# A change to a kernel

A Trainium2 kernel in raw Bass. Each change is traced through the code before it is run; then its result is given, and at the end why.

## The inputs

From the reference program:

~~~python
kernel_name = 'mk_early_fusion_d1_tok_img768_r4_7822e2'
~~~

The reference program's inputs, by name, type and shape:

~~~text
x: float32 [32, 3, 224, 224]
txt: float32 [32, 128, 192]
L0_tok_W_lin: float32 [192, 768]
L0_tok_b_lin: float32 [192]
L0_tok_cls_token: float32 [1, 192]
L0_attn_qkv_w: float32 [3, 192, 192]
L0_attn_c_proj_w: float32 [192, 192]
L0_ffn_shared_gate: float32 [192, 384]
L0_ffn_shared_up: float32 [192, 384]
L0_ffn_shared_down: float32 [384, 192]
L0_ffn_routed_gate: float32 [3, 192, 384]
L0_ffn_routed_up: float32 [3, 192, 384]
L0_ffn_routed_down: float32 [3, 384, 192]
L0_ffn_router_w: float32 [192, 3]
L0_ffn_routing_bias: float32 [3]
~~~

## The kernel

This version passes the check below. Parts that the changes do not touch are left out, as marked.

~~~python
from contextlib import ExitStack
import concourse.bass as bass
from concourse import mybir
F32 = mybir.dt.float32
F32R = mybir.dt.float32r
I32 = mybir.dt.int32
ALU = mybir.AluOpType
ACT = mybir.ActivationFunctionType
AX_X = mybir.AxisListType.X
BATCH, CHANNELS, IMAGE = 32, 3, 224
GRID = 14
PATCH = IMAGE // GRID
PATCH_DIM = CHANNELS * PATCH * PATCH
PATCHES = GRID * GRID
TXT, DIM = 128, 192
HEADS, HEAD_DIM = 12, 16
EXPERTS, INNER = 3, 384
FFNS = EXPERTS + 1
TOKENS = 1 + PATCHES + TXT
LN_EPS, RMS_EPS, ATTN_SCALE = 1e-5, 1.1920928955078125e-07, 0.12
RSQRT_MAGIC = 0x5F3759DF
RSQRT_STEPS = 11
P = 128
H = 64
KT = PATCH_DIM // P
TILES = 3
SEEN = 1 + PATCHES
# ... lines 28 to 31 left out
COLS = 2 * P + COLS2
COLS1 = COLS - P
TILE_AT = [0, P, 2 * P]
TILE_COLS = [P, P, COLS2]
QK = 2 * DIM
REST = DIM - P
WIDE = DIM + REST
BLOCKS = DIM // H
PAIRS = HEADS // 2
GROUP = 4
GROUPS = HEADS // GROUP
SLOT = 32
HALF_V = DIM // 2
QV = DIM + HALF_V
P_LAST = COLS
P_MID = COLS + COLS2
P_COLS = P_MID + COLS1
W_QKV, W_PROJ = 0, 3 * DIM
W_ROWS = 4 * DIM
R_COLS = EXPERTS + EXPERTS % 2
CHUNKS = INNER // P
UNITS = FFNS * CHUNKS
SUMS = 2 * FFNS
SPLIT_AT = [0, 4, 8, 10, 11, 12]
QKV_BANK = [6, 0, 2]
N2_BANK = [3, 0, 1]
VALUE_BANK = [2, 3, 0]
KEEP_BANK = [6, 7, 2, 5]
XT_BANK, YT_BANK, EMBED_BANK, ROUTER_BANK, ROUTE_BANK, PROJ_BANK = 6, 4, 2, 0, 1, 0
SPLIT_PARTS = len(SPLIT_AT) - 1
class Signal:
    def __init__(self, sem, per_batch):
        self.sem, self.per_batch = sem, per_batch
    def at(self, batch, count):
        return self.per_batch * batch + count
def later(batch):
    return not (isinstance(batch, int) and batch == 0)
def build(nc, xp, txt, w_tok, bias, cls, w_a, w_b, w_ffn, w_route, w_down, b_router, rot_cos, rot_sin,
          mask, identity, out):
    with ExitStack() as ctx:
        def sb(name, shape, dt=F32):
            return ctx.enter_context(nc.sbuf_tensor(name, shape, dt))
        def signal(name, per_batch):
            return Signal(ctx.enter_context(nc.semaphore(name)), per_batch)
        def f32(view):
            return view.bitcast(F32)
        ident = sb("ident", [P, P])
        ident_r = sb("ident_r", [P, P], F32R)
        bias_rows = sb("bias_rows", [P, 2, DIM])
        router_bias = sb("router_bias", [R_COLS, 1])
        cos_t = sb("cos_t", [P, TILES, 2 * HEAD_DIM])
        sin_t = sb("sin_t", [P, TILES, HEAD_DIM])
# ... lines 84 to 89 left out
        wf = sb("wf", [P, UNITS, BLOCKS, 2, P], F32R)
        wr = sb("wr", [P, BLOCKS, R_COLS], F32R)
        w_down_s = sb("w_down_s", [P, UNITS, DIM])
        x_s = sb("x_s", [P, KT, SEEN])
# ... lines 94 to 96 left out
        rstd = sb("rstd", [P, 4, TILES])
        rows = sb("rows", [P, TILES, BLOCKS, 2, H])
        xt = sb("xt", [P, 4, COLS], F32R)
        rms = sb("rms", [P, 4, TILES * 2 * HEADS])
        rotated = sb("rotated", [P, TILES * 2 * HEADS, HEAD_DIM])
# ... lines 102 to 105 left out
        residual = sb("residual", [P, TILES, DIM])
        qt = sb("qt", [P, PAIRS, COLS], F32R)
        kt = sb("kt", [P, PAIRS, COLS], F32R)
        probs = sb("probs", [P, HEADS, P_COLS])
        y_cols = sb("y_cols", [P, GROUPS, COLS])
        y_wide = sb("y_wide", [P, TILES, WIDE])
        row_sum = sb("row_sum", [P, TILES, HEADS])
        h1 = sb("h1", [P, TILES, DIM])
        stats2 = sb("stats2", [P, TILES, 6])
        mean_var2 = sb("mean_var2", [P, TILES, 2])
        rstd2 = sb("rstd2", [P, 4, TILES])
        xt2 = sb("xt2", [P, BLOCKS, 2, COLS], F32R)
        route_e = sb("route_e", [P, COLS])
        route = sb("route", [P, 8, TILES, EXPERTS])
        tanh_g = sb("tanh_g", [P, 2, COLS])
        gated = sb("gated", [P, 2, COLS])
        ht = sb("ht", [P, UNITS, COLS])
        o = sb("o", [P, TILES, DIM])
        squares = sb("squares", [P, TILES * QK])
        wide = rows[:].rearrange("p t b a d -> p t (b a d)")[:, :, 0:WIDE]
        ps = ctx.enter_context(nc.psum_tensor("ps", [P, 8, 512], F32))
        GATE, UP = (2, 4, 6), (3, 5, 7)
        s_const = ctx.enter_context(nc.semaphore("constants_loaded"))
        s_tok = ctx.enter_context(nc.semaphore("embed_weights_loaded"))
        s_rows = ctx.enter_context(nc.semaphore("raw_rows_loaded"))
        s_ffn = [ctx.enter_context(nc.semaphore(f"raw_ffn_{j}_loaded")) for j in range(SPLIT_PARTS)]
        s_down = ctx.enter_context(nc.semaphore("raw_down_loaded"))
        s_rows_split = ctx.enter_context(nc.semaphore("rows_split"))
        s_ffn_split = ctx.enter_context(nc.semaphore("ffn_split"))
        s_clear = ctx.enter_context(nc.semaphore("buffers_cleared"))
        s_power = ctx.enter_context(nc.semaphore("power_kept"))
        s_halve = ctx.enter_context(nc.semaphore("down_halved"))
# ... lines 138 to 167 left out
        xt2_hi = signal("xt2_hi", BLOCKS)
        route_exp = signal("route_exp", 1)
# ... lines 170 to 180 left out
        kt_kept = signal("kt_kept", GROUPS)
# ... lines 182 to 188 left out
        xt2_lo = signal("xt2_lo", BLOCKS)
        route_seen = signal("route_seen", 1)
# ... lines 191 to 197 left out
        pick_chain = signal("pick_chain", 7)
        def shaped(view, dims, offset=0):
            return bass.AP(view.tensor, view.offset + offset, [list(view.ap[0]), *dims])
        def accumulator(e, t):
            return ps[0:TILE_COLS[t], (6 if e == 1 else 4) + t // 2, (t % 2) * DIM:(t % 2 + 1) * DIM]
        def split_part(split, high):
            s = 0 if high == (split is q_split) else 1
            return shaped(split[:], [[4 * HEAD_DIM, TILES * PAIRS], [4, HEAD_DIM], [1, 2]], 2 * s)
        def rotated_part(a):
            return shaped(rotated[:], [[2 * HEAD_DIM, TILES * PAIRS], [2, HEAD_DIM], [1, 2]],
                          a * TILES * DIM)
        def qkv_part(t, at, width):
            return ps[:, QKV_BANK[t]:QKV_BANK[t] + 2, at:at + width]
# ... lines 211 to 217 left out
        def turns(engine, turn, last=BATCH - 2):
            with engine.Fori(2, last) as i:
                turn(i, True, True, True, True)
            for i in range(last, BATCH + 1):
                turn(i, i + 2 < BATCH, i + 1 < BATCH, i < BATCH, True)
        def first_turns(turn):
            turn(-1, True, True, False, False)
            turn(0, True, True, True, False)
            turn(1, True, True, True, True)
        @block.sync
        def _(sp):
# ... lines 229 to 247 left out
            def double_rows(m, kept):
                done = qk_doubled[m].sem
                sp.dma_start(f32(qt[1 - kept:P:2, m, :]), f32(qt[kept:P:2, m, :])).then_inc(done, 16)
                sp.dma_start(f32(kt[1 - kept:P:4, m, :]), f32(kt[kept + 2:P:4, m, :])).then_inc(done, 16)
                sp.dma_start(f32(kt[3 - kept:P:4, m, :]), f32(kt[kept:P:4, m, :])).then_inc(done, 16)
            def turn(i, E, L, A, F):
                b0, b1, b2, b3 = i + 2, i + 1, i, i - 1
                if L:
                    if A:
                        sp.wait_ge(h1_ready.sem, h1_ready.at(b2, 1))
                    sp.wait_ge(h0_ready.sem, h0_ready.at(b1, 2))
                    sp.wait_ge(txt_loaded.sem, txt_loaded.at(b1, 32))
# ... lines 260 to 268 left out
                if L:
                    for g in range(GROUPS):
                        sp.wait_ge(qt_kept.sem, qt_kept.at(b1, g + 1))
                        sp.wait_ge(kt_kept.sem, kt_kept.at(b1, g + 1))
                        double_rows(2 * g, 0)
                        double_rows(2 * g + 1, 1)
                if F:
                    sp.wait_ge(summed.sem, summed.at(b3, SUMS))
                    sp.dma_start(out[b3, 0:2 * P, :].rearrange("(t p) d -> p t d", p=P), o[:, 0:2, :]).then_inc(stored.sem, 16)
                    sp.dma_start(out[b3, 2 * P:TOKENS, :], o[0:REAL2, 2, :]).then_inc(stored.sem, 16)
            sp.wait_ge(embedded.sem, embedded.at(0, 1))
            sp.dma_start(x_s[:], xp[1]).then_inc(x_loaded.sem, 16)
# ... lines 281 to 284 left out
        def _(pe):
            def mm(dst, lhs, rhs, first, last):
                return nc.tensor.matmul(dst, lhs, rhs, start=first, stop=last)
            def turned(dst, src, n):
                return nc.tensor.transpose(dst, src, ident[0:n, 0:n])
            def tile_cols(t):
                return slice(TILE_AT[t], TILE_AT[t] + TILE_COLS[t])
            def split_by_rows(dst, act_t, cols, w0, w1):
                w = slice(w0, w1)
                dst = dst[0:cols.stop - cols.start]
                mm(dst, act_t[:, 0, cols], wa_hi[:, w], True, False)
                mm(dst, act_t[:, 0, cols], wa_lo[:, w], False, False)
                mm(dst, act_t[:, 1, cols], wa_hi[:, w], False, False)
                mm(dst, act_t[:, 2, cols], wb[:, w], False, False)
                return mm(dst, act_t[:, 3, cols], wb[:, w], False, True)
            def turn_wide(half, wide, bank, done):
                for t in range(TILES):
                    n = TILE_COLS[t]
                    last = turned(ps[:, bank + half, tile_cols(t)], wide[0:n, t, half * P:half * P + P], n)
                last.then_inc(done.sem, 1)
            def embed(b):
                pe.wait_ge(x_loaded.sem, x_loaded.at(b, 16))
                for t, n in enumerate((P, SEEN1)):
                    for j in range(KT):
                        last = mm(ps[0:n, EMBED_BANK, t * DIM:(t + 1) * DIM], x_s[:, j, t * P:t * P + n],
                                  w_tok_s[:, j, :], j == 0, j == KT - 1)
                last.then_inc(embedded.sem, 1)
            def unit(k, b, L, A):
                if k == 0:
                    pe.wait_ge(xt2_hi.sem, xt2_hi.at(b, BLOCKS))
                    pe.wait_ge(xt2_lo.sem, xt2_lo.at(b, BLOCKS))
                    if L:
                        pe.wait_ge(h0_ready.sem, h0_ready.at(b + 2, 2))
                    if A:
                        pe.wait_ge(qt_kept.sem, qt_kept.at(b + 1, 2))
                elif k == 1:
                    if later(b):
                        pe.wait_ge(summed.sem, summed.at(b - 1, SUMS))
                elif k == 2:
                    if A:
                        pe.wait_ge(qt_kept.sem, qt_kept.at(b + 1, GROUPS))
                        pe.wait_ge(kt_kept.sem, kt_kept.at(b + 1, GROUPS))
                else:
                    pe.wait_ge(h_ready.sem, h_ready.at(b, k - 2))
                for j in range(BLOCKS):
                    for w, x in ((0, 0), (0, 1), (1, 0)):
                        first, last = j + w + x == 0, j == BLOCKS - 1 and w == 1
                        mm(ps[:, GATE[k % 3], 0:COLS], wf[0:H, k, j, w, :], xt2[0:H, j, x, :], first, last)
                        done = mm(ps[:, UP[k % 3], 0:COLS], wf[H:P, k, j, w, :], xt2[H:P, j, x, :], first, last)
                done.then_inc(unit_done.sem, 1)
            def score(n, b, F):
                p = n // 2
                if n:
                    pe.wait_ge(exp_done.sem, exp_done.at(b, n))
                elif F:
                    pe.wait_ge(route_seen.sem, route_seen.at(b - 1, 1))
                if n % 2 == 0:
                    pe.wait_ge(qk_doubled[p].sem, qk_doubled[p].at(b, 48))
                for j in range(2):
                    r = slice(H * j, H * j + H)
                    if n % 2 == 0:
                        mm(ps[:, j, 0:COLS], kt[r, p, 0:P], qt[r, p, :], True, True)
                    else:
                        last = mm(ps[:, j, 0:COLS1], kt[r, p, P:2 * P], qt[r, p, P:COLS], True, True)
                if n % 2 == 0:
                    for j in range(2):
                        r = slice(H * j, H * j + H)
                        last = mm(ps[0:COLS2, j, P_LAST:P_MID], kt[r, p, tile_cols(2)], qt[r, p, tile_cols(2)], True, True)
                last.then_inc(score_done.sem, 1)
            def value(g, b, F):
                if g == 0:
                    pe.wait_ge(v_kept.sem, v_kept.at(b, TILES))
                    if F:
                        pe.wait_ge(h_ready.sem, h_ready.at(b - 1, UNITS - 2))
                elif g == 2:
                    pe.wait_ge(exp_done.sem, exp_done.at(b, 2 * PAIRS))
                pe.wait_ge(masked.sem, masked.at(b, 4 * g + 4))
# ... lines 362 to 369 left out
            def norm1_turn(b, F):
                pe.wait_ge(n1_applied.sem, n1_applied.at(b, 1))
                if F:
                    pe.wait_ge(h_ready.sem, h_ready.at(b - 2, UNITS))
                for half in range(2):
                    turn_wide(half, wide, XT_BANK, n1_turned)
            def y_to_rows(b):
                pe.wait_ge(y_kept.sem, y_kept.at(b, GROUPS))
                for t in range(TILES):
                    n = TILE_COLS[t]
                    for g in range(GROUPS):
                        last = turned(ps[0:n, t, g * P:(g + 1) * P], y_cols[:, g, tile_cols(t)], P)
                last.then_inc(y_turned.sem, 1)
            def project_qkv(t, b, A):
                if t == 0:
                    pe.wait_ge(xt_hi.sem, xt_hi.at(b, 2))
                    pe.wait_ge(xt_lo.sem, xt_lo.at(b, 2))
                    if A:
                        pe.wait_ge(y_ready.sem, y_ready.at(b - 1, 1))
                split_by_rows(ps[:, QKV_BANK[t], 0:QV], xt, tile_cols(t), W_QKV, W_QKV + QV)
                split_by_rows(ps[:, QKV_BANK[t] + 1, 0:QV], xt, tile_cols(t), W_QKV + QV,
                              W_QKV + 2 * QV).then_inc(qkv_done.sem, 1)
            def y_to_cols(b, F):
                pe.wait_ge(y_ready.sem, y_ready.at(b, 1))
                if F:
                    pe.wait_ge(summed.sem, summed.at(b - 1, 2))
                for half in range(2):
                    turn_wide(half, y_wide, YT_BANK, yt_turned)
            def project_y(b):
                pe.wait_ge(yt_hi.sem, yt_hi.at(b, 2))
                pe.wait_ge(yt_lo.sem, yt_lo.at(b, 2))
                for t in range(TILES):
                    last = split_by_rows(ps[:, PROJ_BANK + t // 2, (t % 2) * DIM:(t % 2 + 1) * DIM], xt, tile_cols(t),
                                         W_PROJ, W_PROJ + DIM)
                    if t:
                        last.then_inc(proj_done.sem, 1)
            def norm2_turn(b):
                pe.wait_ge(n2_applied.sem, n2_applied.at(b, 1))
                for j in range(BLOCKS):
                    for t in range(TILES):
                        n = TILE_COLS[t]
                        x = rows[0:n, t, j].rearrange("p a d -> p (a d)")
                        last = turned(ps[:, N2_BANK[j], tile_cols(t)], x, n)
                    last.then_inc(n2_turned.sem, 1)
            def qk_turn(n, b, E):
                g, bank = n // 2, KEEP_BANK[n % 4]
                if n < 2:
                    pe.wait_ge(qk_lo.sem, qk_lo.at(b, n + 1))
                elif n == 2:
                    if E:
                        pe.wait_ge(h0_ready.sem, h0_ready.at(b + 1, 2))
                elif n == 4:
                    pe.wait_ge(qt_kept.sem, qt_kept.at(b, 1))
                elif n == 5:
                    pe.wait_ge(kt_kept.sem, kt_kept.at(b, 1))
                for t in range(TILES):
                    c, at = TILE_COLS[t], t * PAIRS + 2 * g
                    x = (q_split, k_split)[n % 2][0:c, at:at + 2].rearrange("p h d s b -> p (h d s b)")
                    last = nc.tensor.transpose(ps[:, bank, tile_cols(t)].bitcast(F32R), x, ident_r[0:c, 0:c])
                last.then_inc(qk_turned.sem, 1)
            def router(b):
                pe.wait_ge(xt2_hi.sem, xt2_hi.at(b, BLOCKS))
                pe.wait_ge(xt2_lo.sem, xt2_lo.at(b, BLOCKS))
                for j in range(BLOCKS):
                    for x in range(2):
                        last = mm(ps[0:R_COLS, ROUTER_BANK, 0:COLS], wr[:, j, :], xt2[:, j, x, :],
                                  j + x == 0, j + x == BLOCKS)
                last.then_inc(router_done.sem, 1)
            def route_turn(b):
                pe.wait_ge(route_exp.sem, route_exp.at(b, 1))
                for t in range(TILES):
                    n = TILE_COLS[t]
                    last = turned(ps[0:n, ROUTE_BANK, t * P:(t + 1) * P], route_e[:, tile_cols(t)], P)
                last.then_inc(route_turned.sem, 1)
            def down(e, t, b):
                if t == 0 and e == 0:
                    pe.wait_ge(h_ready.sem, h_ready.at(b, UNITS))
                for c in range(CHUNKS):
                    last = mm(accumulator(e, t), ht[:, CHUNKS * e + c, tile_cols(t)], w_down_s[:, CHUNKS * e + c, :],
                              c == 0, c == CHUNKS - 1)
                if t:
                    last.then_inc(down_done.sem, 1)
            def turn(i, E, L, A, F):
                b0, b1, b2, b3 = i + 2, i + 1, i, i - 1
                for k in range(UNITS):
                    if F:
                        unit(k, b3, L, A)
                    if A:
                        score(k, b2, F)
                if A:
                    for g in range(GROUPS):
                        value(g, b2, F)
                if F:
                    down(0, 0, b3)
                if A:
                    y_to_rows(b2)
                if L:
                    norm1_turn(b1, F)
                if F:
                    down(0, 1, b3)
                    down(0, 2, b3)
                if L:
                    for t in range(TILES):
                        project_qkv(t, b1, A)
                if A:
                    y_to_cols(b2, F)
                if F and L:
                    pe.wait_ge(squared.sem, squared.at(b1, 1))
                if F:
                    for t in range(TILES):
                        down(1, t, b3)
                if A and L:
                    pe.wait_ge(squared.sem, squared.at(b1, 2))
                if A:
                    project_y(b2)
                if F:
                    pe.wait_ge(summed.sem, summed.at(b3, 2))
                    for t in range(TILES):
                        down(2, t, b3)
                if L:
                    pe.wait_ge(squared.sem, squared.at(b1, 3))
                if E:
                    embed(b0)
                if A:
                    norm2_turn(b2)
                if F:
                    pe.wait_ge(summed.sem, summed.at(b3, 6))
                    down(3, 0, b3)
                    down(3, 1, b3)
                if L:
                    if F:
                        pe.wait_ge(summed.sem, summed.at(b3, 4))
                    for n in range(2 * GROUPS):
                        qk_turn(n, b1, E)
                if A:
                    router(b2)
                if F:
                    if L:
                        pe.wait_ge(kt_kept.sem, kt_kept.at(b1, 2))
                    down(3, 2, b3)
                if A:
                    route_turn(b2)
            pe.wait_ge(s_clear, 2)
            pe.wait_ge(s_tok, 16)
            embed(0)
            pe.wait_ge(s_const, 16 * 8)
            pe.wait_ge(s_rows_split, 6)
            pe.wait_ge(s_halve, 1)
            turn(-1, True, True, False, False)
            turn(0, True, True, True, False)
            pe.wait_ge(s_ffn_split, 2 * SPLIT_PARTS)
            pe.wait_ge(s_halve, 2)
            turn(1, True, True, True, True)
            turns(pe, turn)
        @block.scalar
        def _(act):
            def copy(dst, src):
                return nc.scalar.activation(dst, src, ACT.Copy)
            def scaled(dst, src, coef, t):
                return nc.scalar.activation(dst, src, ACT.Identity, bias=coef[:, 3, t:t + 1], scale=coef[:, 0, t:t + 1])
            def tanh(k, b):
                act.wait_ge(unit_done.sem, unit_done.at(b, k + 1))
                if k >= 2:
                    act.wait_ge(gate_used.sem, gate_used.at(b, k - 1))
                nc.scalar.activation(tanh_g[:, k % 2, :], ps[:, GATE[k % 3], 0:COLS], ACT.Tanh,
                                     scale=0.5).then_inc(tanh_done.sem, 1)
            def exp(n, b):
                p = 2 * (n // 2)
                act.wait_ge(score_done.sem, score_done.at(b, n + 1))
                if n % 2 == 0:
                    dst, src = probs[:, p:p + 2, 0:P_MID], ps[:, 0:2, 0:P_MID]
                else:
                    dst, src = probs[:, p:p + 2, P_MID:P_COLS], ps[:, 0:2, 0:COLS1]
                nc.scalar.activation(dst, src, ACT.Exp, scale=ATTN_SCALE).then_inc(exp_done.sem, 1)
            def keep_high(h, dst, bank, turned, b, done):
                act.wait_ge(turned.sem, turned.at(b, h + 1))
                copy(dst, ps[:, bank, 0:COLS]).then_inc(done.sem, 1)
            def turn(i, E, L, A, F):
                b0, b1, b2, b3 = i + 2, i + 1, i, i - 1
# ... lines 549 to 563 left out
                if A:
                    for g in range(GROUPS):
                        act.wait_ge(value_done.sem, value_done.at(b2, g + 1))
                        copy(y_cols[:, g, :], ps[:, VALUE_BANK[g], 0:COLS]).then_inc(y_kept.sem, 1)
                if L:
                    for h in range(2):
                        keep_high(h, xt[:, 2 * h, :], XT_BANK + h, n1_turned, b1, xt_hi)
                    for t in range(TILES):
                        act.wait_ge(qkv_done.sem, qkv_done.at(b1, t + 1))
                        raw_qk = shaped(rotated[:], [[TILES * DIM, 2], [1, DIM]], t * DIM)
                        copy(raw_qk, qkv_part(t, 0, DIM)).then_inc(qk_kept.sem, 1)
                        copy(v_ones[:, :, t, :, 0:HEAD_DIM],
                             qkv_part(t, DIM, HALF_V).rearrange("p a (h d) -> p a h d", d=HEAD_DIM)).then_inc(v_kept.sem, 1)
                        sq = shaped(squares[:], [[TILES * DIM, 2], [1, DIM]], t * DIM)
                        nc.scalar.activation(sq, qkv_part(t, 0, DIM), ACT.Square,
                                             scale=HEAD_DIM ** -0.5).then_inc(squared.sem, 1)
                if A:
                    for h in range(2):
                        keep_high(h, xt[:, 2 * h, :], YT_BANK + h, yt_turned, b2, yt_hi)
                    act.wait_ge(n2_ready.sem, n2_ready.at(b2, 1))
                    for t in range(TILES):
                        twice = shaped(h1[:], [[H, BLOCKS], [0, 2], [1, H]], t * DIM)
                        last = scaled(rows[:, t], twice, rstd2, t)
                    last.then_inc(n2_applied.sem, 1)
                if L:
                    for a, split in enumerate((q_split, k_split)):
                        act.wait_ge(rot_ready.sem, rot_ready.at(b1, a + 1))
                        copy(split_part(split, True), rotated_part(a)).then_inc(qk_hi.sem, 1)
                if A:
                    for j in range(BLOCKS):
                        keep_high(j, xt2[:, j, 0, :], N2_BANK[j], n2_turned, b2, xt2_hi)
                if L:
                    for g in range(GROUPS):
                        act.wait_ge(qk_turned.sem, qk_turned.at(b1, 2 * g + 1))
                        twice = shaped(ps[:], [[0, 2], [1, COLS]], KEEP_BANK[2 * g % 4] * 512)
                        copy(qt[:, 2 * g:2 * g + 2, :], twice).then_inc(qt_kept.sem, 1)
                if A:
                    act.wait_ge(router_done.sem, router_done.at(b2, 1))
                    nc.scalar.activation(route_e[0:R_COLS, :], ps[0:R_COLS, ROUTER_BANK, 0:COLS], ACT.Exp, scale=-1.0,
                                         bias=router_bias[:, 0:1]).then_inc(route_exp.sem, 1)
            act.wait_ge(s_halve, 1)
            first_turns(turn)
            turns(act, turn)
        @block.gpsimd
        def _(pool):
            def mask_last(p, b):
                pool.wait_ge(exp_done.sem, exp_done.at(b, 2 * p + 1))
                d = probs[0:REAL2, 2 * p:2 * p + 2, P_LAST:P_MID]
                nc.gpsimd.tensor_tensor(d, d, shaped(causal[0:REAL2], [[0, 2], [1, COLS2]]), ALU.mult).then_inc(masked.sem, 1)
            def mask_full(p, b):
                pool.wait_ge(exp_done.sem, exp_done.at(b, 2 * p + 2))
                d = shaped(probs[:], [[P_COLS, 2], [P_MID, 2], [1, P]], 2 * p * P_COLS)
                nc.gpsimd.tensor_tensor(d, d, shaped(causal[:], [[0, 2], [0, 2], [1, P]]), ALU.mult).then_inc(masked.sem, 1)
            def inverse_root(b, moments, mv, coef, root, ready):
                pool.wait_ge(moments.sem, moments.at(b, 1))
                nc.gpsimd.tensor_tensor(coef[:, 1, :], mv[:, :, 1], power[:, 0, :], ALU.add).then_inc(root.sem, 1)
                pool.wait_ge(root.sem, root.at(b, 1))
                nc.gpsimd.tensor_tensor(coef[:, 0, :], coef[:, 1, :], power[:, 1, :], ALU.pow).then_inc(root.sem, 1)
                pool.wait_ge(root.sem, root.at(b, 2))
                nc.gpsimd.tensor_tensor(coef[:, 2, :], mv[:, :, 0], coef[:, 0, :], ALU.mult).then_inc(root.sem, 1)
                pool.wait_ge(root.sem, root.at(b, 3))
                nc.gpsimd.tensor_tensor(coef[:, 3, :], coef[:, 2, :], power[:, 2, :], ALU.mult).then_inc(ready.sem, 1)
            def turn(i, E, L, A, F):
                for p in range(PAIRS):
                    if A:
                        mask_last(p, i)
                        mask_full(p, i)
                    if L and p == 1:
                        inverse_root(i + 1, n1_moments, mean_var, rstd, n1_root, n1_ready)
                if A:
                    inverse_root(i, n2_moments, mean_var2, rstd2, n2_root, n2_ready)
# ... lines 635 to 640 left out
        def _(dve):
            v = nc.vector
            def gate(k, b):
                dve.wait_ge(tanh_done.sem, tanh_done.at(b, k + 1))
                v.scalar_tensor_tensor(out=gated[:, k % 2, :], in0=tanh_g[:, k % 2, :], scalar=1.0,
                                       in1=ps[:, GATE[k % 3], 0:COLS], op0=ALU.add, op1=ALU.mult).then_inc(gate_used.sem, 1)
            def up(k, b):
                dve.wait_ge(gate_used.sem, gate_used.at(b, k + 1))
                v.tensor_tensor(ht[:, k, :], gated[:, k % 2, :], ps[:, UP[k % 3], 0:COLS], ALU.mult).then_inc(h_ready.sem, 1)
            def sum_up(n, b):
                e = n // 2
                dve.wait_ge(down_done.sem, down_done.at(b, n + 1))
                if n == 0 and later(b):
                    dve.wait_ge(stored.sem, stored.at(b - 1, 32))
                if e:
                    dve.wait_ge(summed.sem, summed.at(b, n - 1))
                for t in ((0, 1), (2,))[n % 2]:
                    c, d = TILE_COLS[t], accumulator(e, t)
                    if e == 0:
                        last = v.tensor_tensor(o[0:c, t, :], d, h1[0:c, t, :], ALU.add)
                    else:
                        last = v.scalar_tensor_tensor(out=o[0:c, t, :], in0=d, scalar=route[0:c, 6, t, e - 1:e],
                                                      in1=o[0:c, t, :], op0=ALU.mult, op1=ALU.add)
                last.then_inc(summed.sem, 1)
            def embed_sum(b):
                dve.wait_ge(embedded.sem, embedded.at(b, 1))
                if later(b):
                    dve.wait_ge(res_copied.sem, res_copied.at(b - 1, 16))
                    dve.wait_ge(n1_applied.sem, n1_applied.at(b - 1, 1))
                for t, n in enumerate((P, SEEN1)):
                    v.tensor_tensor(h0[0:n, t, :], ps[0:n, EMBED_BANK, t * DIM:(t + 1) * DIM],
                                    bias_rows[0:n, t, :], ALU.add).then_inc(h0_ready.sem, 1)
            def moments(x, st, chain, b, coef, mv, done):
                for t in range(TILES):
                    last = v.bn_stats(st[:, t, :], x[:, t, :])
                last.then_inc(chain.sem, 1)
                dve.wait_ge(chain.sem, chain.at(b, 1))
                v.tensor_copy(coef[:, 2, 0:1], st[:, 0, 0:1])
                for t in range(TILES):
                    last = v.bn_aggr(mv[:, t, :], st[:, t, :])
                last.then_inc(done.sem, 1)
            def keep_low(h, dst, hi, bank, high, b, low):
                dve.wait_ge(high.sem, high.at(b, h + 1))
                v.tensor_tensor(dst, ps[:, bank, 0:COLS], f32(hi), ALU.subtract).then_inc(low.sem, 1)
            half = HEAD_DIM // 2
            def rotate(t, b):
                rot = shaped(rotated[:], [[TILES * DIM, 2], [2 * HEAD_DIM, PAIRS], [1, 2 * HEAD_DIM]], t * DIM)
                dve.wait_ge(qk_kept.sem, qk_kept.at(b, t + 1))
                for a in range(2):
                    s = shaped(sin_t[:], [[0, 2], [0, PAIRS], [1, half]], t * HEAD_DIM + a * half)
                    cross = shaped(crossed[:], [[TILES * DIM // 2, 2], [HEAD_DIM, PAIRS], [1, half]],
                                   t * DIM // 2 + a * half)
                    v.tensor_tensor(cross, rot[:, :, :, HEAD_DIM * (1 - a):HEAD_DIM * (1 - a) + half], s,
                                    ALU.mult).then_inc(rot_crossed.sem, 1)
                c = shaped(cos_t[:], [[0, 2], [0, PAIRS], [1, 2 * HEAD_DIM]], t * 2 * HEAD_DIM)
                dve.wait_ge(rot_crossed.sem, rot_crossed.at(b, 2 * t + 2))
                v.tensor_tensor(rot, rot, c, ALU.mult).then_inc(rot_scaled.sem, 1)
            def rms_sum(b):
                dve.wait_ge(squared.sem, squared.at(b, TILES))
                src = shaped(squares[:], [[2 * HEAD_DIM, TILES * HEADS], [1, 2], [2, HEAD_DIM]])
                dst = shaped(rms[:, 1, :], [[2, TILES * HEADS], [1, 2]])
                v.tensor_reduce(dst, src, AX_X, ALU.add).then_inc(rms_chain.sem, 1)
            def rotate_add(b):
                r = shaped(rotated[:], [[2 * HEAD_DIM, TILES * HEADS], [HEAD_DIM, 2], [1, half]])
                cr = shaped(crossed[:], [[HEAD_DIM, TILES * HEADS], [half, 2], [1, half]])
                dve.wait_ge(rot_scaled.sem, rot_scaled.at(b, TILES))
                v.tensor_tensor(r, r, cr, ALU.add).then_inc(rot_added.sem, 1)
            def rms_step(n, b):
                x, y, tmp = rms[:, 1, :], rms[:, 0, :], rms[:, 2, :]
                dve.wait_ge(rms_chain.sem, rms_chain.at(b, n + 1))
                if n == 0:
                    last = v.tensor_scalar(x, x, RMS_EPS, None, ALU.add)
                elif n == 1:
                    last = v.tensor_scalar(y.bitcast(I32), x.bitcast(I32), 1, None, ALU.logical_shift_right)
                elif n == 2:
                    last = v.tensor_scalar(y.bitcast(I32), y.bitcast(I32), -1.0, float(RSQRT_MAGIC), ALU.mult, ALU.add)
                elif n % 3 == 0:
                    last = v.tensor_tensor(tmp, y, y, ALU.mult)
                elif n % 3 == 1:
                    last = v.scalar_tensor_tensor(out=tmp, in0=tmp, scalar=-0.5, in1=x, op0=ALU.mult, op1=ALU.mult)
                else:
                    last = v.scalar_tensor_tensor(out=y, in0=tmp, scalar=1.5, in1=y, op0=ALU.add, op1=ALU.mult)
                last.then_inc(rms_chain.sem, 1)
            def rms_scale(a, b):
                if a == 0:
                    dve.wait_ge(rot_added.sem, rot_added.at(b, 1))
                    dve.wait_ge(rms_chain.sem, rms_chain.at(b, 2 + RSQRT_STEPS))
                scale = shaped(rms[:, 0, :], [[2, TILES * PAIRS], [0, HEAD_DIM], [1, 2]], a * TILES * HEADS)
                v.tensor_tensor(rotated_part(a), rotated_part(a), scale, ALU.mult).then_inc(rot_ready.sem, 1)
            def low_part(a, b):
                dve.wait_ge(qk_hi.sem, qk_hi.at(b, a + 1))
                split = (q_split, k_split)[a]
                v.tensor_tensor(split_part(split, False), rotated_part(a), f32(split_part(split, True)),
                                ALU.subtract).then_inc(qk_lo.sem, 1)
            def keep_k(g, b):
                dve.wait_ge(qk_turned.sem, qk_turned.at(b, 2 * g + 2))
                twice = shaped(ps[:], [[0, 2], [1, COLS]], KEEP_BANK[(2 * g + 1) % 4] * 512)
                v.tensor_copy(kt[:, 2 * g:2 * g + 2, :], twice).then_inc(kt_kept.sem, 1)
            def divide_rows(b):
                dve.wait_ge(y_turned.sem, y_turned.at(b, 1))
                yr = ps[:, 0:TILES, 0:QK].rearrange("p t (h s) -> p t h s", h=HEADS)
                v.reciprocal(row_sum[:, 0:2, :], yr[:, 0:2, :, HEAD_DIM]).then_inc(row_chain.sem, 1)
                v.reciprocal(row_sum[0:COLS2, 2, :], yr[0:COLS2, 2, :, HEAD_DIM]).then_inc(row_chain.sem, 1)
                dve.wait_ge(row_chain.sem, row_chain.at(b, 2))
                for at, first in ((0, 0), (DIM, P // HEAD_DIM)):
                    n = HEADS - first
                    last = v.tensor_tensor(y_wide[:, :, at:at + n * HEAD_DIM].rearrange("p t (h d) -> p t h d", h=n),
                                           yr[:, :, first:HEADS, 0:HEAD_DIM],
                                           shaped(row_sum[:], [[HEADS, TILES], [1, n], [0, HEAD_DIM]], first), ALU.mult)
                last.then_inc(y_ready.sem, 1)
            def add_residual(b):
                dve.wait_ge(res_copied.sem, res_copied.at(b, 16))
                dve.wait_ge(proj_done.sem, proj_done.at(b, 1))
                v.tensor_tensor(h1[:, 0:2].rearrange("p t d -> p (t d)"), ps[:, PROJ_BANK, 0:QK],
                                residual[:, 0:2].rearrange("p t d -> p (t d)"), ALU.add)
                dve.wait_ge(proj_done.sem, proj_done.at(b, 2))
                v.tensor_tensor(h1[:, 2], ps[:, PROJ_BANK + 1, 0:DIM], residual[:, 2], ALU.add).then_inc(h1_ready.sem, 1)
            def route_sum(b):
                dve.wait_ge(route_turned.sem, route_turned.at(b, 1))
                e = shaped(ps[:], [[P, TILES], [1, EXPERTS]], ROUTE_BANK * 512)
                v.tensor_scalar(route[:, 1], e, 1.0, None, ALU.add).then_inc(route_seen.sem, 1)
            def route_pick(n, b):
                s = [route[:, 2, :, e] for e in range(EXPERTS)]
                keep = [route[:, 3, :, e] for e in range(EXPERTS)]
                m = [route[:, 4, :, e] for e in range(EXPERTS)]
                if n == 0:
                    dve.wait_ge(route_seen.sem, route_seen.at(b, 1))
                    last = v.reciprocal(route[:, 2], route[:, 1])
                else:
                    dve.wait_ge(pick_chain.sem, pick_chain.at(b, n))
                if n == 1:
# ... lines 772 to 774 left out
                    last = v.tensor_tensor(keep[1], s[1], s[2], ALU.is_ge)
                elif n == 2:
                    v.tensor_tensor(keep[0], s[0], m[0], ALU.is_ge)
                    v.tensor_tensor(keep[1], keep[1], m[1], ALU.max)
                    last = v.tensor_tensor(keep[2], s[2], m[2], ALU.is_gt)
                elif n == 3:
                    last = v.tensor_tensor(route[:, 5], route[:, 2], route[:, 3], ALU.mult)
                elif n == 4:
                    last = v.tensor_reduce(route[:, 4, :, 0], route[:, 5], AX_X, ALU.add)
                elif n == 5:
                    last = v.reciprocal(route[:, 4, :, 1], route[:, 4, :, 0])
                elif n == 6:
                    total = shaped(route[:, 4, :, 1:2], [[EXPERTS, TILES], [0, EXPERTS]])
                    last = v.tensor_tensor(route[:, 6], route[:, 5], total, ALU.mult)
                last.then_inc(pick_chain.sem, 1)
            def turn(i, E, L, A, F):
                b0, b1, b2, b3 = i + 2, i + 1, i, i - 1
                if F and later(b3):
                    sum_up(6, b3 - 1)
                    sum_up(7, b3 - 1)
                for k in range(UNITS):
                    if F:
                        gate(k, b3)
                        up(k, b3)
                    if k == 1 and L:
                        dve.wait_ge(txt_loaded.sem, txt_loaded.at(b1, 32))
                        dve.wait_ge(h0_ready.sem, h0_ready.at(b1, 2))
                        moments(h0, stats, stats_chain, b1, rstd, mean_var, n1_moments)
                if F:
                    for n in range(7):
                        route_pick(n, b3)
                if A:
                    divide_rows(b2)
                if L:
                    for h in range(2):
                        keep_low(h, xt[:, 2 * h + 1, :], xt[:, 2 * h, :], XT_BANK + h, xt_hi, b1, xt_lo)
                if F:
                    sum_up(0, b3)
                    sum_up(1, b3)
                if L:
                    for t in range(TILES):
                        rotate(t, b1)
                if A:
                    for h in range(2):
                        keep_low(h, xt[:, 2 * h + 1, :], xt[:, 2 * h, :], YT_BANK + h, yt_hi, b2, yt_lo)
                if L:
                    rms_sum(b1)
                    for n in range(5):
                        rms_step(n, b1)
                if A:
                    add_residual(b2)
                    dve.wait_ge(h1_ready.sem, h1_ready.at(b2, 1))
                    moments(h1, stats2, stats2_chain, b2, rstd2, mean_var2, n2_moments)
                if L:
                    for n in range(5, 1 + RSQRT_STEPS):
                        rms_step(n, b1)
                    rotate_add(b1)
                    for a in range(2):
                        rms_scale(a, b1)
                if F:
                    for n in range(2, 6):
                        sum_up(n, b3)
                if L:
                    low_part(0, b1)
                    low_part(1, b1)
                if E:
                    embed_sum(b0)
                if A:
                    for j in range(BLOCKS):
                        keep_low(j, xt2[:, j, 1, :], xt2[:, j, 0, :], N2_BANK[j], xt2_hi, b2, xt2_lo)
                if L:
                    for g in range(GROUPS):
                        keep_k(g, b1)
                if A:
                    route_sum(b2)
            v.memset(h0[:], 0.0).then_inc(s_clear, 1)
            v.memset(ps[:], 0.0).then_inc(s_clear, 1)
            v.memset(v_ones[:], 1.0)
            v.memset(row_sum[:], 1.0)
            v.memset(route_e[:], 0.0)
            dve.wait_ge(s_const, 16 * 8)
            v.tensor_scalar(router_bias[:], router_bias[:], -1.0, None, ALU.mult)
            v.tensor_copy(ident_r[:], ident[:]).then_inc(s_halve, 1)
            embed_sum(0)
            dve.wait_ge(s_rows, 16 * 3)
            v.tensor_copy(wa_hi[:], raw_a).then_inc(s_rows_split, 1)
            v.tensor_copy(wb[:], raw_b).then_inc(s_rows_split, 1)
# ... lines 862 to 880 left out
def kernel(x, txt, L0_tok_W_lin, L0_tok_b_lin, L0_tok_cls_token, L0_attn_qkv_w, L0_attn_c_proj_w,
# ... lines 882 to 925 left out
    for name, a in sent.items():
        a = np.ascontiguousarray(a)
        arrays[f"in_{name}"] = a
        args[name] = nc.dram_tensor(f"in_{name}", a.shape, mybir.dt.from_np(a.dtype), kind="ExternalInput").ap()
    args["bias"] = args["bias"][0]
    out = nc.dram_tensor("out_0", (BATCH, TOKENS, DIM), F32, kind="ExternalOutput").ap()
# ... lines 932 to 935 left out
~~~

## The check

Each version is built for the chip and then run in the instruction-level simulator with its race detector on. The run must end, and the outputs must be finite and agree with the reference within bounds. A version can fail by a data race, a semaphore race, a deadlock, NaN or inf, wrong values, a read of memory that it has not written, or a refusal by the build. The simulator fills memory that was never written with NaN and refuses most reads of bytes that still belong to an earlier tile.

## Change 1, to the kernel above

~~~diff
--- before.py
+++ after.py
@@ -56,8 +56,8 @@
 QKV_BANK = [6, 0, 2]
 N2_BANK = [3, 0, 1]
 VALUE_BANK = [2, 3, 0]
-KEEP_BANK = [6, 7, 2, 5]
-XT_BANK, YT_BANK, EMBED_BANK, ROUTER_BANK, ROUTE_BANK, PROJ_BANK = 6, 4, 2, 0, 1, 0
+KEEP_BANK = [6, 7, 2, 3, 6, 7]
+XT_BANK, YT_BANK, EMBED_BANK, ROUTER_BANK, ROUTE_BANK, PROJ_BANK = 6, 4, 2, 0, 7, 0
 SPLIT_PARTS = len(SPLIT_AT) - 1
 class Signal:
     def __init__(self, sem, per_batch):
@@ -317,6 +317,7 @@
                         pe.wait_ge(h0_ready.sem, h0_ready.at(b + 2, 2))
                     if A:
                         pe.wait_ge(qt_kept.sem, qt_kept.at(b + 1, 2))
+                        pe.wait_ge(kt_kept.sem, kt_kept.at(b + 1, 2))
                 elif k == 1:
                     if later(b):
                         pe.wait_ge(summed.sem, summed.at(b - 1, SUMS))
@@ -324,6 +325,7 @@
                     if A:
                         pe.wait_ge(qt_kept.sem, qt_kept.at(b + 1, GROUPS))
                         pe.wait_ge(kt_kept.sem, kt_kept.at(b + 1, GROUPS))
+                    pe.wait_ge(route_seen.sem, route_seen.at(b, 1))
                 else:
                     pe.wait_ge(h_ready.sem, h_ready.at(b, k - 2))
                 for j in range(BLOCKS):
@@ -337,7 +339,7 @@
                 if n:
                     pe.wait_ge(exp_done.sem, exp_done.at(b, n))
                 elif F:
-                    pe.wait_ge(route_seen.sem, route_seen.at(b - 1, 1))
+                    pe.wait_ge(route_exp.sem, route_exp.at(b - 1, 1))
                 if n % 2 == 0:
                     pe.wait_ge(qk_doubled[p].sem, qk_doubled[p].at(b, 48))
                 for j in range(2):
@@ -411,13 +413,16 @@
                         x = rows[0:n, t, j].rearrange("p a d -> p (a d)")
                         last = turned(ps[:, N2_BANK[j], tile_cols(t)], x, n)
                     last.then_inc(n2_turned.sem, 1)
-            def qk_turn(n, b, E):
-                g, bank = n // 2, KEEP_BANK[n % 4]
+            def qk_turn(n, b, E, A):
+                g, bank = n // 2, KEEP_BANK[n]
                 if n < 2:
                     pe.wait_ge(qk_lo.sem, qk_lo.at(b, n + 1))
                 elif n == 2:
                     if E:
                         pe.wait_ge(h0_ready.sem, h0_ready.at(b + 1, 2))
+                elif n == 3:
+                    if A:
+                        pe.wait_ge(xt2_lo.sem, xt2_lo.at(b - 1, 1))
                 elif n == 4:
                     pe.wait_ge(qt_kept.sem, qt_kept.at(b, 1))
                 elif n == 5:
@@ -454,6 +459,10 @@
                 for k in range(UNITS):
                     if F:
                         unit(k, b3, L, A)
+                    if F and k == 0:
+                        if A:
+                            pe.wait_ge(kt_kept.sem, kt_kept.at(b2, GROUPS))
+                        route_turn(b3)
                     if A:
                         score(k, b2, F)
                 if A:
@@ -500,15 +509,11 @@
                     if F:
                         pe.wait_ge(summed.sem, summed.at(b3, 4))
                     for n in range(2 * GROUPS):
-                        qk_turn(n, b1, E)
+                        qk_turn(n, b1, E, A)
+                if F:
+                    down(3, 2, b3)
                 if A:
                     router(b2)
-                if F:
-                    if L:
-                        pe.wait_ge(kt_kept.sem, kt_kept.at(b1, 2))
-                    down(3, 2, b3)
-                if A:
-                    route_turn(b2)
             pe.wait_ge(s_clear, 2)
             pe.wait_ge(s_tok, 16)
             embed(0)
@@ -595,7 +600,7 @@
                 if L:
                     for g in range(GROUPS):
                         act.wait_ge(qk_turned.sem, qk_turned.at(b1, 2 * g + 1))
-                        twice = shaped(ps[:], [[0, 2], [1, COLS]], KEEP_BANK[2 * g % 4] * 512)
+                        twice = shaped(ps[:], [[0, 2], [1, COLS]], KEEP_BANK[2 * g] * 512)
                         copy(qt[:, 2 * g:2 * g + 2, :], twice).then_inc(qt_kept.sem, 1)
                 if A:
                     act.wait_ge(router_done.sem, router_done.at(b2, 1))
@@ -683,6 +688,8 @@
                 dve.wait_ge(high.sem, high.at(b, h + 1))
                 v.tensor_tensor(dst, ps[:, bank, 0:COLS], f32(hi), ALU.subtract).then_inc(low.sem, 1)
             half = HEAD_DIM // 2
+            def norm2_low(j, b):
+                keep_low(j, xt2[:, j, 1, :], xt2[:, j, 0, :], N2_BANK[j], xt2_hi, b, xt2_lo)
             def rotate(t, b):
                 rot = shaped(rotated[:], [[TILES * DIM, 2], [2 * HEAD_DIM, PAIRS], [1, 2 * HEAD_DIM]], t * DIM)
                 dve.wait_ge(qk_kept.sem, qk_kept.at(b, t + 1))
@@ -734,7 +741,7 @@
                                 ALU.subtract).then_inc(qk_lo.sem, 1)
             def keep_k(g, b):
                 dve.wait_ge(qk_turned.sem, qk_turned.at(b, 2 * g + 2))
-                twice = shaped(ps[:], [[0, 2], [1, COLS]], KEEP_BANK[(2 * g + 1) % 4] * 512)
+                twice = shaped(ps[:], [[0, 2], [1, COLS]], KEEP_BANK[2 * g + 1] * 512)
                 v.tensor_copy(kt[:, 2 * g:2 * g + 2, :], twice).then_inc(kt_kept.sem, 1)
             def divide_rows(b):
                 dve.wait_ge(y_turned.sem, y_turned.at(b, 1))
@@ -792,6 +799,8 @@
                 if F and later(b3):
                     sum_up(6, b3 - 1)
                     sum_up(7, b3 - 1)
+                if F:
+                    route_sum(b3)
                 for k in range(UNITS):
                     if F:
                         gate(k, b3)
@@ -828,25 +837,27 @@
                 if L:
                     for n in range(5, 1 + RSQRT_STEPS):
                         rms_step(n, b1)
+                if F:
+                    for n in range(2, 6):
+                        sum_up(n, b3)
+                if L:
                     rotate_add(b1)
                     for a in range(2):
                         rms_scale(a, b1)
-                if F:
-                    for n in range(2, 6):
-                        sum_up(n, b3)
-                if L:
                     low_part(0, b1)
                     low_part(1, b1)
                 if E:
                     embed_sum(b0)
                 if A:
-                    for j in range(BLOCKS):
-                        keep_low(j, xt2[:, j, 1, :], xt2[:, j, 0, :], N2_BANK[j], xt2_hi, b2, xt2_lo)
-                if L:
-                    for g in range(GROUPS):
-                        keep_k(g, b1)
-                if A:
-                    route_sum(b2)
+                    norm2_low(0, b2)
+                if L:
+                    keep_k(0, b1)
+                if A:
+                    norm2_low(1, b2)
+                    norm2_low(2, b2)
+                if L:
+                    keep_k(1, b1)
+                    keep_k(2, b1)
             v.memset(h0[:], 0.0).then_inc(s_clear, 1)
             v.memset(ps[:], 0.0).then_inc(s_clear, 1)
             v.memset(v_ones[:], 1.0)
~~~

### Trace

1. Hunks in order.
- Constants: `KEEP_BANK` becomes [6,7,2,3,6,7]; `ROUTE_BANK` moves from 1 to 7.
- `unit` k=0 gains a `kt_kept.at(b+1,2)` wait; k=2 gains `route_seen.at(b,1)`.
- `score` n=0 waits on `route_exp` instead of `route_seen`.
- `qk_turn` indexes `KEEP_BANK[n]`; n=3 waits on `xt2_lo.at(b-1,1)`.
- PE `turn`: `route_turn(b3)` moves behind unit 0, after `kt_kept.at(b2,GROUPS)`; `down(3,2)` moves before `router` and loses its `kt_kept` wait.
- ACT qt copy and DVE `keep_k` use the new indices.
- `norm2_low` wraps `keep_low`.
- DVE `turn`: `route_sum(b3)` moves to the head; `sum_up(2..5)` precede `rotate_add`; `norm2_low` and `keep_k` interleave.

2. Bank map. Old n=0..5 gave 6,7,2,5,6,7; new gives 6,7,2,3,6,7. Only n=3 changes, bank 5 to 3. ACT reads indices 0,2,4 (banks 6,2,6); `keep_k` reads 1,3,5 (banks 7,3,7). Both match the writers, and index 5 is in range.

3. Bank 3 before `qk_turn(3)`. `norm2_turn` j=0 wrote it (`N2_BANK[0]` = 3). ACT `keep_high(0)` reads it, then DVE `norm2_low(0,b2)` after `xt2_hi.at(b,1)`. With b=b1, `xt2_lo.at(b-1,1)` = 3·b2+1 is the increment of `norm2_low(0,b2)`, which covers both readers. Turn 0: value 1. Turn -1 has A false and no norm2 data. Older readers: `up` for UP[0] is covered by `h_ready.at(b,UNITS)` in `down(0,0)`; the y_cols copy of VALUE_BANK[1] by `y_kept`; `qkv_part(2)` (banks 2,3) by `squared.at(b1,3)`. The added wait closes it.

4. Bank 3 after `qk_turn(3)`. `keep_k(1,b1)` reads it, raising `kt_kept` to 3·b1+2. The next writer is unit 0 (UP[0] = 3) in turn i+1 with b = i, waiting for `kt_kept.at(i+1,2)`, which is that value. Turn 0 has no units: value and `project_qkv(2)` write bank 3 after `score`, whose `qk_doubled` waits follow the sync queue's `kt_kept.at(b1,g+1)` waits, 48 being three DMAs of 16. `score(10)` needs p=5, hence g=2. In turn 32 A is false, but L was false in turn 31, so no `qk_turn` ran.

5. `down(3,2)` without the `kt_kept` wait. `accumulator(3,2)` is bank 4+1 = 5. No k transpose lands there now. The previous reader is `sum_up(5)` of `accumulator(2,2)`, covered by `summed.at(b3,6)` before `down(3,0)`. The `down_done` order is unchanged: `down(3,1)` gives 7, `down(3,2)` gives 8. Unit 1 (banks 4,5) still waits for `summed.at(b-1,SUMS)`, and b3 in turn i is b-1 only in turn i+1... unit 1 of turn i+1 has b = i, b-1 = i-1 = old b3, consistent. The removed wait guarded only the old bank use.

6. Bank 7 before `route_turn(b3)` in turn i. Last writer: `qk_turn(5,b1)` of turn i-1, batch i = b2. Its reader `keep_k(2)` gives `kt_kept.at(b2,3)`, the added wait. Turn 1: value 6. Is bank 7 safe when A is false (turn 32, batch 31)? In turn 31 L is false. Bank 7 users there: `route_turn(30)`, read by `route_sum(30)`, covered by `route_seen.at(30,1)` in unit 2; units 2,5,8,11 of batch 30, read by `up`, covered by `h_ready.at(30,12)` in `down(0,0)`; and `accumulator(1,2)` = bank 6+1 = 7, read by `sum_up(3,30)`, covered by `summed.at(b3,6)` in turn 31. Turn 30 also has L true only for b1 = 31 (i+1 < 32), and that k data is consumed before turn 31's unit 2. No reader is left open.

7. Bank 7 after `route_turn`. `route_sum(b)` reads it after `route_turned.at(b,1)`. The next writer is unit 2 (UP[2] = 7), which waits for `route_seen.at(b,1)`. Columns written: t·128 for t=0..2, at most 384 of 512. Tile 2 writes only `COLS2` partitions while `route_sum` reads all 128. The other partitions hold earlier matmul data or the `memset(ps)` zeros, so they are written and finite. They flow into `route` rows beyond c, and `sum_up` uses `route[0:c,...]` only. Could `reciprocal(stale+1)` give inf? Only at a stale value of exactly -1.0. In `route_pick` n=5 a zero sum of kept values needs exact cancellation. The stale data is now k transposes or `accumulator(1,2)` leftovers instead of bank 1 data; a remote risk, and n=1 is partly left out.

8. Bank 1 and bank 0 at `score(0,b,F)`. It writes banks 0 and 1. Bank 0's last reader is the ACT Exp of the router for batch b-1, signalled by `route_exp.at(b-1,1)`, now waited for. Bank 1's last readers are `keep_high(2)` and `norm2_low(2)` of batch b-1; unit 0 precedes and waits for `xt2_lo.at(b3,3)`. In turn 0 F is false and nothing of batch -1 exists.

9. `route_e`. ACT writes it at the end of turn i-1 and PE reads it at the head of turn i after `route_exp`. The next ACT write, at the end of turn i, waits for `router_done.at(b2,1)`; the router matmuls follow `route_turn` on PE, and the Trainium skill (PSUM page) states that matmuls complete in program order. Further, unit 2 waited for `route_seen`, which follows `route_turned`. Ordered both ways.

10. `route[:,1]`. `route_sum(b3)` writes it; the previous reader `route_pick(0,b3-1)` was followed by a DVE wait on `pick_chain` a turn earlier. `route_pick(0,b3)` waits for `route_seen.at(b3,1)`. `route[:,6]` is untouched, and `sum_up(6,7)` still read it before the new pick. Counts: F holds for turns 1..32, batches 0..31, so `route_turn` and `route_sum` run 32 times, one increment each, as `route_exp` does under A.

11. Deadlock at the head of turn i? DVE: `sum_up(6,7)` need `down_done` 7, 8 from PE turn i-1. `route_sum` needs `route_turn`, which needs unit 0 issued (`xt2_lo`, `h0_ready`, `kt_kept` from DVE turn i-1; `xt2_hi`, `qt_kept` from ACT) and `route_exp` from ACT's tail. None needs DVE turn i. Unit 1 needs the `sum_up(7)` already done. Unit 2 needs `route_seen`, given before `gate(0)`. ACT's tanh and exp lines are left out; they wait on `unit_done`, `score_done` and `gate_used`, all reachable in this order.

12. Deadlock at the tail? PE: `norm2_turn`, `summed` 6, `qk_turn` 0,1 (`qk_lo`), 2 (`h0_ready`), 3 (`xt2_lo` 1), 5 (`kt_kept` 1), `router` (`xt2_lo` 3). DVE: `low_part`, `embed_sum`, `norm2_low(0)` (needs `xt2_hi` 1, from `n2_turned`), `keep_k(0)` (needs `qk_turned` 2), `norm2_low(1,2)`, `keep_k(1,2)`. Every one of these DVE waits on PE's signals is met by earlier PE work. ACT runs the `qk_hi` copies before `keep_high`; these need `rot_ready`, now behind `sum_up(2..5)`. `sum_up(5)` needs `down(2,2)`, which PE issues after `project_y` and `summed.at(b3,2)`, with no need of `rot_ready`. `sum_up(2,3)` need `down(1,·)`, earlier still. The chain has no cycle.

13. Bank collisions from the interleave. `norm2_low(j)` follows ACT's read through `xt2_hi`. `keep_k` reads 7,3,7 while ACT reads 6,2,6. `router` writes bank 0 after `xt2_lo` 3. `qk_turn(1)` into bank 7 follows `summed.at(b3,4)`, and `qk_turn(5)` follows `kt_kept.at(b,1)`. `rotate_add` and `rms_scale` keep their own waits. Semaphore increments stay single-engine and in order.

14. Weighing. Each moved bank use has a wait on its last reader and its next writer, counts match, and no cycle was found. The riskiest new access is `route_turn` into bank 7, closed by `kt_kept.at(b2, GROUPS)` before it and `route_seen.at(b, 1)` in unit 2 after it. The remaining risk is stale rows in step 7 and the left-out lines. The version is expected to pass.

Verdict before the run: it passes the check (chance of passing: 85 in 100).

### Result

The version produced NaN or inf.

~~~text
NonfiniteError: route has 1 nonfinite elements, 0.26041666666666663%
~~~

## Trying a fix

Step 7. One element at 0.2604% means 384 read, P by TILES: possibly from `route_pick` n=5, a zero sum in tile 2 beyond `COLS2`. `ROUTE_BANK` 7 supplies those rows. A repair keeps stale rows out of `route`.

~~~diff
--- before.py
+++ after.py
@@ -765,6 +765,8 @@
             def route_sum(b):
                 dve.wait_ge(route_turned.sem, route_turned.at(b, 1))
-                e = shaped(ps[:], [[P, TILES], [1, EXPERTS]], ROUTE_BANK * 512)
-                v.tensor_scalar(route[:, 1], e, 1.0, None, ALU.add).then_inc(route_seen.sem, 1)
+                e = shaped(ps[:], [[P, 2], [1, EXPERTS]], ROUTE_BANK * 512)
+                v.tensor_scalar(route[:, 1, 0:2], e, 1.0, None, ALU.add)
+                v.tensor_scalar(route[0:COLS2, 1, 2], ps[0:COLS2, ROUTE_BANK, 2 * P:2 * P + EXPERTS], 1.0, None,
+                                ALU.add).then_inc(route_seen.sem, 1)
             def route_pick(n, b):
                 s = [route[:, 2, :, e] for e in range(EXPERTS)]
@@ -863,4 +865,5 @@
             v.memset(v_ones[:], 1.0)
             v.memset(row_sum[:], 1.0)
+            v.memset(route[:], 1.0)
             v.memset(route_e[:], 0.0)
             dve.wait_ge(s_const, 16 * 8)
~~~

Tile 2 now takes only the `COLS2` rows that `route_turn` writes. Later rows keep 1.0 from the single `memset`, so their three scores are equal, `keep[1]` is 1 and the sum is not zero. `route_seen` still rises once per batch, on the second of two in-order Vector instructions. The risks are the race detector's view of the new `memset` and the split write, and a second fault that the early stop hid. Chance of passing: 86 in 100.

The patched version passed the check.

The pass confirms that the unwritten rows of tile 2 were the source. It does not single out the zero sum: an inf from `v.reciprocal(route[:, 2], route[:, 1])`, read through a 384-element slice, fits too. "`keep[1]` is 1" also rests on left-out lines, which set `m[1]`. The patch cures the fault for one more Vector instruction per batch and one `memset`; it was not run on a chip.

## Why change 1 failed

The rule under this check is that most reads may cover only written rows with finite values, so every later result that is read again must be finite too, whether or not the output uses it. `route_turn` writes tile 2 on `COLS2` partitions, and the old `route_sum` read all of them. No line protected this before the change: bank 1 held fp32 `norm2_turn` data there. By the code only the checker objects: the steps work per partition and `sum_up` reads `route[0:c, 6, ...]`.

The trace in hindsight. Step 7 reached the place and let it go as "a remote risk". That fits full-precision values, which hardly ever hit an exact value, and the step took comfort from `sum_up` using `route[0:c,...]` only. Two things in the printed code spoke against it. `qk_turn` transposes `k_split`, whose high part is a copy from which `low_part` forms a remainder, so it is likely rounded and an exact hit is likelier. The two reciprocals also run over the pad rows once per batch, for 32 batches. Step 14 listed the risk, yet ranked the bank ordering above it.

Step 7 also named "`accumulator(1,2)` leftovers", which is false for these bytes: that accumulator covers columns 0:192 and partitions below `COLS2`. In turn 32 the stale bytes come from the UP output of turn 31's unit 11. The patched version passed without any change to the waits, so the ordering steps hid no second fault that the check could show.

To carry over. When a PSUM buffer moves to another bank and its reader covers more partitions than its writer, name what the new bank holds in those partitions. Follow those values through every reciprocal, and count it a real risk when they can be negative or rounded, even if the rows are never used.
